# Moving the next batch tile's embedding transposes and layout copies into the current tile, with the dense slot moved to the end of the gathered slots

A Trainium2 kernel in raw Bass, reviewed for correctness before it was run.

## The reference

~~~python
import numpy as np
import jax
import jax.numpy as jnp
def _softmax(x, axis=-1):
    return jax.nn.softmax(x, axis=axis)
def _gelu(x):
    return jax.nn.gelu(x, approximate=True)
def _silu(x):
    return jax.nn.silu(x)
def _sigmoid(x):
    return jax.nn.sigmoid(x)
def _layernorm(x, axis=-1, eps=1e-05):
    m = jnp.mean(x, axis=axis, keepdims=True)
    v = jnp.var(x, axis=axis, keepdims=True)
    return (x - m) / jnp.sqrt(v + eps)
def _scatter_add(tgt, idx, src, axis=0):
    return tgt.at[idx].add(src)
def _segment_sum(src, seg, n):
    return jax.ops.segment_sum(src, seg, n)
kernel_name = 'mk_dlrm_tower_d1_rec_r8_52d903'
def setup_inputs(seed: int=0):
    np.random.seed(seed)
    _w = jnp.asarray
    def _rec_inputs():
        import jax
        import jax.numpy as jnp
        _tk = jax.random.key(seed)
        ids = jnp.stack([jax.random.randint(jax.random.fold_in(_tk, 200 + f), (512,), 0, v, jnp.int32) for f, v in enumerate([12500, 12500, 1250, 12500, 12500, 125000, 1000, 1000, 1000, 12500, 12500, 1250, 1000, 1000, 12500, 1250, 12500, 12500, 1250, 1000, 1000, 1000, 1000, 1000, 1000, 1000])], axis=1)
        tbl_0 = 0.05 * jax.random.normal(jax.random.fold_in(_tk, 500 + 0), (12500, 128), jnp.float32)
        tbl_1 = 0.05 * jax.random.normal(jax.random.fold_in(_tk, 500 + 1), (12500, 128), jnp.float32)
        tbl_2 = 0.05 * jax.random.normal(jax.random.fold_in(_tk, 500 + 2), (1250, 128), jnp.float32)
        tbl_3 = 0.05 * jax.random.normal(jax.random.fold_in(_tk, 500 + 3), (12500, 128), jnp.float32)
        tbl_4 = 0.05 * jax.random.normal(jax.random.fold_in(_tk, 500 + 4), (12500, 128), jnp.float32)
        tbl_5 = 0.05 * jax.random.normal(jax.random.fold_in(_tk, 500 + 5), (125000, 128), jnp.float32)
        tbl_6 = 0.05 * jax.random.normal(jax.random.fold_in(_tk, 500 + 6), (1000, 128), jnp.float32)
        tbl_7 = 0.05 * jax.random.normal(jax.random.fold_in(_tk, 500 + 7), (1000, 128), jnp.float32)
        tbl_8 = 0.05 * jax.random.normal(jax.random.fold_in(_tk, 500 + 8), (1000, 128), jnp.float32)
        tbl_9 = 0.05 * jax.random.normal(jax.random.fold_in(_tk, 500 + 9), (12500, 128), jnp.float32)
        tbl_10 = 0.05 * jax.random.normal(jax.random.fold_in(_tk, 500 + 10), (12500, 128), jnp.float32)
        tbl_11 = 0.05 * jax.random.normal(jax.random.fold_in(_tk, 500 + 11), (1250, 128), jnp.float32)
        tbl_12 = 0.05 * jax.random.normal(jax.random.fold_in(_tk, 500 + 12), (1000, 128), jnp.float32)
        tbl_13 = 0.05 * jax.random.normal(jax.random.fold_in(_tk, 500 + 13), (1000, 128), jnp.float32)
        tbl_14 = 0.05 * jax.random.normal(jax.random.fold_in(_tk, 500 + 14), (12500, 128), jnp.float32)
        tbl_15 = 0.05 * jax.random.normal(jax.random.fold_in(_tk, 500 + 15), (1250, 128), jnp.float32)
        tbl_16 = 0.05 * jax.random.normal(jax.random.fold_in(_tk, 500 + 16), (12500, 128), jnp.float32)
        tbl_17 = 0.05 * jax.random.normal(jax.random.fold_in(_tk, 500 + 17), (12500, 128), jnp.float32)
        tbl_18 = 0.05 * jax.random.normal(jax.random.fold_in(_tk, 500 + 18), (1250, 128), jnp.float32)
        tbl_19 = 0.05 * jax.random.normal(jax.random.fold_in(_tk, 500 + 19), (1000, 128), jnp.float32)
        tbl_20 = 0.05 * jax.random.normal(jax.random.fold_in(_tk, 500 + 20), (1000, 128), jnp.float32)
        tbl_21 = 0.05 * jax.random.normal(jax.random.fold_in(_tk, 500 + 21), (1000, 128), jnp.float32)
        tbl_22 = 0.05 * jax.random.normal(jax.random.fold_in(_tk, 500 + 22), (1000, 128), jnp.float32)
        tbl_23 = 0.05 * jax.random.normal(jax.random.fold_in(_tk, 500 + 23), (1000, 128), jnp.float32)
        tbl_24 = 0.05 * jax.random.normal(jax.random.fold_in(_tk, 500 + 24), (1000, 128), jnp.float32)
        tbl_25 = 0.05 * jax.random.normal(jax.random.fold_in(_tk, 500 + 25), (1000, 128), jnp.float32)
        _rk = jax.random.fold_in(_tk, 7)
        r_dense_features = -0.000292821 + 1.00034 * jax.random.normal(jax.random.fold_in(_rk, 101), (512, 128), jnp.float32)
        W_top1 = 0.0405887 * jax.random.normal(jax.random.fold_in(_tk, 801), (607, 512), jnp.float32)
        W_top2 = 0.0441942 * jax.random.normal(jax.random.fold_in(_tk, 802), (512, 256), jnp.float32)
        W_top3 = 0.0625 * jax.random.normal(jax.random.fold_in(_tk, 803), (256, 1), jnp.float32)
        b_top1 = jnp.zeros((512,), jnp.float32)
        b_top2 = jnp.zeros((256,), jnp.float32)
        return (r_dense_features, ids, tbl_0, tbl_1, tbl_2, tbl_3, tbl_4, tbl_5, tbl_6, tbl_7, tbl_8, tbl_9, tbl_10, tbl_11, tbl_12, tbl_13, tbl_14, tbl_15, tbl_16, tbl_17, tbl_18, tbl_19, tbl_20, tbl_21, tbl_22, tbl_23, tbl_24, tbl_25, W_top1, b_top1, W_top2, b_top2, W_top3)
    r_dense_features, ids, tbl_0, tbl_1, tbl_2, tbl_3, tbl_4, tbl_5, tbl_6, tbl_7, tbl_8, tbl_9, tbl_10, tbl_11, tbl_12, tbl_13, tbl_14, tbl_15, tbl_16, tbl_17, tbl_18, tbl_19, tbl_20, tbl_21, tbl_22, tbl_23, tbl_24, tbl_25, W_top1, b_top1, W_top2, b_top2, W_top3 = _rec_inputs()
    def _L0_rec_setup():
        import jax, jax.numpy as jnp
        import numpy as np
        F = 26
        _TRIU_I, _TRIU_J = np.triu_indices(F + 1, k=1)
        key = jax.random.key(seed)
        k1, k2 = jax.random.split(key)
        B, D = (4096, 128)
        dense_features = jax.random.normal(k1, (B, D), dtype=jnp.float32)
        sparse_features = jax.random.normal(k2, (B, F, D), dtype=jnp.float32)
        return {'dense_features': dense_features, 'sparse_features': sparse_features}
    _L0_rec_all = _L0_rec_setup()
    _L0_rec_in = {k: v for k, v in _L0_rec_all.items() if k in ()}
    del _L0_rec_all
    return {'r_dense_features': r_dense_features, 'ids': ids, 'tbl_0': tbl_0, 'tbl_1': tbl_1, 'tbl_2': tbl_2, 'tbl_3': tbl_3, 'tbl_4': tbl_4, 'tbl_5': tbl_5, 'tbl_6': tbl_6, 'tbl_7': tbl_7, 'tbl_8': tbl_8, 'tbl_9': tbl_9, 'tbl_10': tbl_10, 'tbl_11': tbl_11, 'tbl_12': tbl_12, 'tbl_13': tbl_13, 'tbl_14': tbl_14, 'tbl_15': tbl_15, 'tbl_16': tbl_16, 'tbl_17': tbl_17, 'tbl_18': tbl_18, 'tbl_19': tbl_19, 'tbl_20': tbl_20, 'tbl_21': tbl_21, 'tbl_22': tbl_22, 'tbl_23': tbl_23, 'tbl_24': tbl_24, 'tbl_25': tbl_25, 'W_top1': W_top1, 'b_top1': b_top1, 'W_top2': W_top2, 'b_top2': b_top2, 'W_top3': W_top3}
def reference(r_dense_features, ids, tbl_0, tbl_1, tbl_2, tbl_3, tbl_4, tbl_5, tbl_6, tbl_7, tbl_8, tbl_9, tbl_10, tbl_11, tbl_12, tbl_13, tbl_14, tbl_15, tbl_16, tbl_17, tbl_18, tbl_19, tbl_20, tbl_21, tbl_22, tbl_23, tbl_24, tbl_25, W_top1, b_top1, W_top2, b_top2, W_top3):
    import jax
    import jax.numpy as jnp
    def _L0_rec_ref(dense_features, sparse_features):
        import jax, jax.numpy as jnp
        import numpy as np
        F = 26
        _TRIU_I, _TRIU_J = np.triu_indices(F + 1, k=1)
        combined = jnp.concatenate([dense_features[:, None, :], sparse_features], axis=1)
        interactions = jnp.einsum('bfd,bgd->bfg', combined, combined)
        interactions_flat = interactions[:, _TRIU_I, _TRIU_J]
        return jnp.concatenate([dense_features, interactions_flat], axis=1)
    e = jnp.stack([tbl_0[ids[:, 0]], tbl_1[ids[:, 1]], tbl_2[ids[:, 2]], tbl_3[ids[:, 3]], tbl_4[ids[:, 4]], tbl_5[ids[:, 5]], tbl_6[ids[:, 6]], tbl_7[ids[:, 7]], tbl_8[ids[:, 8]], tbl_9[ids[:, 9]], tbl_10[ids[:, 10]], tbl_11[ids[:, 11]], tbl_12[ids[:, 12]], tbl_13[ids[:, 13]], tbl_14[ids[:, 14]], tbl_15[ids[:, 15]], tbl_16[ids[:, 16]], tbl_17[ids[:, 17]], tbl_18[ids[:, 18]], tbl_19[ids[:, 19]], tbl_20[ids[:, 20]], tbl_21[ids[:, 21]], tbl_22[ids[:, 22]], tbl_23[ids[:, 23]], tbl_24[ids[:, 24]], tbl_25[ids[:, 25]]], axis=1)
    z = _L0_rec_ref(r_dense_features, e)
    z = z.reshape(z.shape[0], -1)
    h = jnp.concatenate([z, r_dense_features], axis=1)
    h = jnp.maximum(h @ W_top1 + b_top1, 0.0)
    h = jnp.maximum(h @ W_top2 + b_top2, 0.0)
    y = h @ W_top3
    return y
_drawn_inputs = setup_inputs
def setup_inputs(seed=0):
    import zlib
    import numpy as np
    out = dict(_drawn_inputs(seed))
    spreads = {'b_top1': (0.0, 0.1), 'b_top2': (0.0, 0.1)}
    factors = {}
    for name, (base, spread) in spreads.items():
        noise = np.random.default_rng([zlib.crc32(name.encode()), seed]).standard_normal(out[name].shape)
        drawn = base * np.exp(spread * noise) if base else spread * noise
        out[name] = jnp.asarray(drawn.astype(out[name].dtype))
    for name, factor in factors.items():
        out[name] = (out[name] * factor).astype(out[name].dtype)
    return out
~~~

## The kernel before

This version passed the check below.

~~~python
import concourse.bass as bass
from concourse import mybir
from contextlib import ExitStack
P = 128
NF = 26
D = 128
BATCH = 512
TILES = BATCH // P
SLOTS = NF + 1
ROWS = 32
QUADS = 4
HALF = (SLOTS - 1) // 2
Z_CHUNKS = 3
Z_RUNS = SLOTS // Z_CHUNKS
Z_ROWS = Z_RUNS * HALF
WRAP = SLOTS + HALF
H1, H2 = 512, 256
M1, M2 = H1 // P, H2 // P
OH_TABLES = 5
G_TABLES = NF - OH_TABLES
OH_ROUNDS = [3, OH_TABLES - 3]
VOCAB = 1000
CH = 8
VP = VOCAB // CH
def groups_of(n, count):
    cuts = [n * i // count for i in range(count + 1)]
    return list(zip(cuts[:-1], cuts[1:]))
GROUPS = groups_of(1 + G_TABLES, 6)
NG = len(GROUPS)
def dlrm_tower(nc, dense, ids_p, ids_t, tables, w1_pairs, w1_dense, b1, w2, b2, w3, out):
    f32, i32, u32 = mybir.dt.float32, mybir.dt.int32, mybir.dt.uint32
    ALU, ACT = mybir.AluOpType, mybir.ActivationFunctionType
    with ExitStack() as ctx:
        def sb(name, shape, dt=f32):
            return ctx.enter_context(nc.sbuf_tensor(name, shape, dt))
        def bank(name, cols=512):
            return ctx.enter_context(nc.psum_tensor(name, [P, cols], f32))
        def sem(name):
            return ctx.enter_context(nc.semaphore(name))
        ident = sb("ident", [P, P])
        row_id = sb("row_id", [P, CH])
        ids_sb = sb("ids_sb", [P, TILES, NF], i32)
        ids_bc = sb("ids_bc", [P, OH_TABLES, P], i32)
        tab_sb = sb("tab_sb", [P, OH_TABLES, CH, D])
        onehot = [sb(f"onehot{r}", [P, n, CH, P]) for r, n in enumerate(OH_ROUNDS)]
        emb = sb("emb", [P, 1 + G_TABLES, D])
        XT = sb("XT", [P, P, ROWS])
        denseT = sb("denseT", [P, P])
        Zd = sb("Zd", [P, ROWS * (WRAP + 1)])
        pairs = sb("pairs", [P, SLOTS * HALF])
        zT = sb("zT", [P, Z_CHUNKS, P])
        w1_sb = sb("w1_sb", [P, Z_CHUNKS, H1])
        w1d_sb = sb("w1d_sb", [P, 2, H1])
        w1s_sb = sb("w1s_sb", [P, H1])
        w2_sb = sb("w2_sb", [P, M1, H2])
        w3_sb = sb("w3_sb", [P, M2])
        b1_sb = sb("b1_sb", [P, M1])
        b2_sb = sb("b2_sb", [P, M2])
        h1T = sb("h1T", [P, M1, P])
        h2T = sb("h2T", [P, M2, P])
        y_row = sb("y_row", [1, BATCH])
        bank_xt = [bank("bank_xt0"), bank("bank_xt1")]
        bank_gram = bank("bank_gram", 1024)
        bank_z = bank("bank_z")
        bank_h2 = bank("bank_h2")
        bank_oh = bank("bank_oh")
        bank_ids = bank("bank_ids")
        ids_loaded = sem("ids_loaded")
        ids_bc_loaded = sem("ids_bc_loaded")
        tab_loaded = [sem(f"tab_loaded{r}") for r in range(len(OH_ROUNDS))]
        w1d_loaded = sem("w1d_loaded")
        weights_loaded = sem("weights_loaded")
        dense_loaded = sem("dense_loaded")
        gathered = [sem(f"gathered{g}") for g in range(NG)]
        consts_part = sem("consts_part")
        consts_ready = sem("consts_ready")
        pad_zeroed = sem("pad_zeroed")
        w1s_ready = sem("w1s_ready")
        transposed = sem("transposed")
        xt_ready = [sem("xt_ready0"), sem("xt_ready1")]
        ids_spread = sem("ids_spread")
        onehot_ready = sem("onehot_ready")
        picked = sem("picked")
        picked_laid = sem("picked_laid")
        gram_ready = sem("gram_ready")
        gram_spread = sem("gram_spread")
        pairs_ready = sem("pairs_ready")
        z_ready = sem("z_ready")
        zT_ready = sem("zT_ready")
        h1_sum = sem("h1_sum")
        h1_act = sem("h1_act")
        h1_dve = sem("h1_dve")
        h2_sum = sem("h2_sum")
        h2_act = sem("h2_act")
        h2_dve = sem("h2_dve")
        y_sum = sem("y_sum")
        y_ready = sem("y_ready")
        stored = sem("stored")
        R = len(OH_ROUNDS)
        oh_first = [sum(OH_ROUNDS[:r]) for r in range(R)]
        g_dmas = [hi - max(lo, 1) for lo, hi in GROUPS]
        block = ctx.enter_context(nc.Block())
        @block.sync
        def _(sp):
            def load_dense(t):
                sp.dma_start(emb[:, 0, :], dense[bass.ds(t * P, P), :]).then_inc(dense_loaded, 16)
            def load_ids_bc(t):
                src = ids_t[bass.ds(t, 1), G_TABLES:NF, :].rearrange("a f b -> a (f b)").to_broadcast((VP, OH_TABLES * P))
                sp.dma_start(ids_bc[0:VP, :, :].rearrange("p f b -> p (f b)"), src).then_inc(ids_bc_loaded, 16)
            sp.dma_start(ids_sb[:, :, :], ids_p).then_inc(ids_loaded, 16)
            load_ids_bc(0)
            load_dense(0)
            for r, n in enumerate(OH_ROUNDS):
                for k in range(oh_first[r], oh_first[r] + n):
                    sp.dma_start(tab_sb[0:VP, k, :, :],
                                 tables[G_TABLES + k].rearrange("(p c) d -> p c d", c=CH)).then_inc(tab_loaded[r], 16)
            sp.dma_start(w1d_sb[:, :, :], w1_dense.rearrange("(a p) h -> p a h", p=P)).then_inc(w1d_loaded, 16)
            sp.dma_start(w1_sb[0:Z_ROWS, :, :], w1_pairs.rearrange("(q k) h -> k q h", k=Z_ROWS)).then_inc(weights_loaded, 16)
            sp.dma_start(w2_sb[:, :, :], w2.rearrange("(k p) h -> p k h", p=P)).then_inc(weights_loaded, 16)
            sp.dma_start(b1_sb[:, :], b1).then_inc(weights_loaded, 16)
            sp.dma_start(b2_sb[:, :], b2).then_inc(weights_loaded, 16)
            sp.dma_start(w3_sb[:, :], w3).then_inc(weights_loaded, 16)
            with sp.Fori(0, TILES - 1) as t:
                sp.wait_ge(ids_spread, t * R + R)
                load_ids_bc(t + 1)
                sp.wait_ge(transposed, t * NG + 1)
                load_dense(t + 1)
            sp.wait_ge(y_ready, TILES)
            sp.dma_start(out.rearrange("b o -> o b"), y_row[:, :]).then_inc(stored, 16)
            sp.wait_ge(stored, 16)
        @block.gpsimd
        def _(pool):
            pool.memset(ident[:, :], 0.0).then_inc(consts_part, 1)
            pool.iota(row_id[:, :], pattern=[[1, CH]], base=0, channel_multiplier=CH,
                      allow_small_or_imprecise_dtypes=True).then_inc(consts_ready, 1)
            pool.wait_ge(consts_part, 1)
            pool.affine_select(out=ident[:, :], in_=ident[:, :], compare_op=ALU.not_equal, fill=1.0,
                               base=0, pattern=[[-1, P]], channel_multiplier=1).then_inc(consts_ready, 1)
            def gather_group(t, g):
                lo, hi = GROUPS[g]
                for slot in range(max(lo, 1), hi):
                    f = slot - 1
                    pool.indirect_dma_start(
                        out=emb[:, slot, :], out_offset=None, in_=tables[f][:, :],
                        in_offset=bass.IndirectOffsetOnAxis(ap=ids_sb[:, t, f:f + 1].bitcast(u32), axis=0),
                    ).then_inc(gathered[g], 16)
            pool.wait_ge(ids_loaded, 16)
            for t in range(TILES):
                for g in range(NG):
                    if t:
                        pool.wait_ge(transposed, (t - 1) * NG + g + 1)
                    gather_group(t, g)
        @block.tensor
        def _(pe):
            def pick_rows(t):
                for r, n in enumerate(OH_ROUNDS):
                    pe.wait_ge(onehot_ready, t * R + r + 1)
                    pe.wait_ge(picked_laid, t * R + r)
                    for j in range(n):
                        for c in range(CH):
                            last = nc.tensor.matmul(bank_oh[:, j * P:(j + 1) * P],
                                                    tab_sb[0:VP, oh_first[r] + j, c, :],
                                                    onehot[r][0:VP, j, c, :],
                                                    start=(c == 0), stop=(c == CH - 1))
                    last.then_inc(picked, 1)
            def tile(t, more):
                for g, (lo, hi) in enumerate(GROUPS):
                    pe.wait_ge(gathered[g], t * (16 * g_dmas[g]) + 16 * g_dmas[g])
                    if lo == 0:
                        pe.wait_ge(dense_loaded, t * 16 + 16)
                    pe.wait_ge(xt_ready[g % 2], t * (NG // 2) + g // 2)
                    for slot in range(lo, hi):
                        last = nc.tensor.transpose(bank_xt[g % 2][:, (slot - lo) * P:(slot - lo + 1) * P],
                                                   emb[:, slot, :], ident[:, :])
                    last.then_inc(transposed, 1)
                pe.wait_ge(xt_ready[0], t * (NG // 2) + NG // 2)
                pe.wait_ge(xt_ready[1], t * (NG // 2) + NG // 2)
                pe.wait_ge(picked_laid, t * R + R)
                pe.wait_ge(h1_act, t)
                pe.wait_ge(h1_dve, t)
                for i in range(P // QUADS):
                    for s in range(QUADS):
                        b = s * ROWS + i
                        last = nc.tensor.matmul(bank_gram[s * ROWS:(s + 1) * ROWS, i * ROWS:i * ROWS + SLOTS],
                                                XT[:, b, :], XT[:, b, 0:SLOTS], start=True, stop=True)
                last.then_inc(gram_ready, 1)
                if more:
                    pick_rows(t + 1)
                pe.wait_ge(pairs_ready, t + 1)
                pe.wait_ge(h2_act, t)
                for q in range(Z_CHUNKS):
                    last = nc.tensor.transpose(bank_z[0:Z_ROWS, q * P:(q + 1) * P],
                                               pairs[:, q * Z_ROWS:(q + 1) * Z_ROWS], ident[:, :])
                last.then_inc(z_ready, 1)
                pe.wait_ge(zT_ready, t + 1)
                pe.wait_ge(w1s_ready, 1)
                pe.wait_ge(weights_loaded, 16 * 5)
                for m in range(M1):
                    sums = bank_gram[:, (m // 2) * 512 + (m % 2) * P:(m // 2) * 512 + (m % 2 + 1) * P]
                    cols = slice(m * P, (m + 1) * P)
                    nc.tensor.matmul(sums, w1s_sb[:, cols], denseT[:, :], start=True, stop=False)
                    for q in range(Z_CHUNKS):
                        last = nc.tensor.matmul(sums, w1_sb[0:Z_ROWS, q, cols], zT[0:Z_ROWS, q, :],
                                                start=False, stop=(q == Z_CHUNKS - 1))
                    if m % 2:
                        last.then_inc(h1_sum, 1)
                pe.wait_ge(h1_act, t + 1)
                pe.wait_ge(h2_dve, t)
                pe.wait_ge(y_ready, t)
                for m in range(M2):
                    sums = (bank_z, bank_h2)[m][:, 0:P]
                    for k in range(M1):
                        if m == 0 and k == M1 // 2:
                            pe.wait_ge(h1_dve, t + 1)
                        last = nc.tensor.matmul(sums, w2_sb[:, k, m * P:(m + 1) * P], h1T[:, k, :],
                                                start=(k == 0), stop=(k == M1 - 1))
                    last.then_inc(h2_sum, 1)
                pe.wait_ge(h2_act, t + 1)
                pe.wait_ge(h2_dve, t + 1)
                for k in range(M2):
                    last = nc.tensor.matmul(bank_h2[0:1, 2 * P:3 * P], w3_sb[:, k:k + 1], h2T[:, k, :],
                                            start=(k == 0), stop=(k == M2 - 1))
                last.then_inc(y_sum, 1)
            for r in range(R):
                pe.wait_ge(tab_loaded[r], 16 * OH_ROUNDS[r])
            pick_rows(0)
            pe.wait_ge(consts_ready, 2)
            tile(0, True)
            with pe.Fori(1, TILES - 1) as t:
                tile(t, True)
            tile(TILES - 1, False)
        @block.vector
        def _(dve):
            def compare(t, r):
                n = OH_ROUNDS[r]
                dve.wait_ge(ids_spread, t * R + r + 1)
                for j in range(n):
                    last = nc.vector.tensor_tensor(
                        onehot[r][0:VP, j, :, :],
                        bank_ids[0:VP, j * P:(j + 1) * P].rearrange("p (a b) -> p a b", a=1).to_broadcast((VP, CH, P)),
                        row_id[0:VP, :].rearrange("p (c a) -> p c a", a=1).to_broadcast((VP, CH, P)),
                        ALU.is_equal)
                last.then_inc(onehot_ready, 1)
            def tile(t, more):
                for g in range(0, NG, 2):
                    if more and g // 2 < R:
                        dve.wait_ge(picked, t * R + g // 2 + 1)
                        compare(t + 1, g // 2)
                    lo, hi = GROUPS[g]
                    dve.wait_ge(transposed, t * NG + g + 1)
                    if lo == 0:
                        nc.vector.tensor_copy(denseT[:, :], bank_xt[0][:, 0:P])
                    nc.vector.tensor_copy(XT[:, :, lo:hi].rearrange("p b s -> p s b"),
                                          bank_xt[0][:, 0:(hi - lo) * P].rearrange("p (s b) -> p s b", b=P)
                                          ).then_inc(xt_ready[0], 1)
                dve.wait_ge(gram_ready, t + 1)
                dve.wait_ge(pairs_ready, t)
                gram = bank_gram[:, :].rearrange("p (i c) -> p c i", c=ROWS)
                zd = Zd[:, 0:ROWS * WRAP].rearrange("p (r c) -> p c r", c=WRAP)
                nc.vector.transpose(zd[:, 0:SLOTS, :], gram[:, 0:SLOTS, :])
                nc.vector.transpose(zd[:, SLOTS:WRAP, :], gram[:, 0:HALF, :]).then_inc(gram_spread, 1)
                dve.wait_ge(h1_sum, t * 2 + 2)
                for m in range(M1 // 2, M1):
                    last = nc.vector.tensor_scalar(h1T[:, m, :], bank_gram[:, 512 + (m % 2) * P:512 + (m % 2 + 1) * P],
                                                   b1_sb[:, m:m + 1], 0.0, ALU.add, ALU.max)
                last.then_inc(h1_dve, 1)
                dve.wait_ge(h2_sum, t * 2 + 2)
                nc.vector.tensor_scalar(h2T[:, 1, :], bank_h2[:, 0:P], b2_sb[:, 1:2], 0.0,
                                        ALU.add, ALU.max).then_inc(h2_dve, 1)
            nc.vector.memset(XT[:, :, SLOTS:ROWS], 0.0).then_inc(pad_zeroed, 1)
            dve.wait_ge(consts_ready, 2)
            for r in range(R):
                compare(0, r)
            dve.wait_ge(w1d_loaded, 16)
            nc.vector.tensor_tensor(w1s_sb[:, :], w1d_sb[:, 0, :], w1d_sb[:, 1, :], ALU.add).then_inc(w1s_ready, 1)
            dve.wait_ge(weights_loaded, 16 * 5)
            tile(0, True)
            with dve.Fori(1, TILES - 1) as t:
                tile(t, True)
            tile(TILES - 1, False)
        @block.scalar
        def _(act):
            def spread_ids(t, r):
                a, n = oh_first[r], OH_ROUNDS[r]
                if r == 0:
                    act.wait_ge(ids_bc_loaded, t * 16 + 16)
                act.wait_ge(onehot_ready, t * R + r)
                nc.scalar.copy(bank_ids[0:VP, 0:n * P],
                               ids_bc[0:VP, a:a + n, :].rearrange("p f b -> p (f b)")).then_inc(ids_spread, 1)
            def lay_picked(t, r):
                a, n = oh_first[r], OH_ROUNDS[r]
                act.wait_ge(picked, t * R + r + 1)
                slot = 1 + G_TABLES + a
                nc.scalar.copy(XT[:, :, slot:slot + n].rearrange("p b s -> p s b"),
                               bank_oh[:, 0:n * P].rearrange("p (s b) -> p s b", b=P)).then_inc(picked_laid, 1)
            def tile(t, more):
                for g in range(1, NG, 2):
                    if more and g // 2 < R:
                        spread_ids(t + 1, g // 2)
                    lo, hi = GROUPS[g]
                    act.wait_ge(transposed, t * NG + g + 1)
                    nc.scalar.copy(XT[:, :, lo:hi].rearrange("p b s -> p s b"),
                                   bank_xt[1][:, 0:(hi - lo) * P].rearrange("p (s b) -> p s b", b=P)
                                   ).then_inc(xt_ready[1], 1)
                if more:
                    for r in range(R):
                        lay_picked(t + 1, r)
                act.wait_ge(gram_spread, t + 1)
                act.wait_ge(z_ready, t)
                nc.scalar.copy(pairs[:, :].rearrange("p (j s) -> p j s", s=HALF),
                               Zd[:, :].rearrange("p (r c) -> p r c", c=WRAP + 1)[:, 0:SLOTS, 1:1 + HALF]
                               ).then_inc(pairs_ready, 1)
                act.wait_ge(z_ready, t + 1)
                nc.scalar.copy(zT[0:Z_ROWS, :, :].rearrange("p q b -> p (q b)"),
                               bank_z[0:Z_ROWS, 0:Z_CHUNKS * P]).then_inc(zT_ready, 1)
                act.wait_ge(h1_sum, t * 2 + 1)
                for m in range(M1 // 2):
                    last = nc.scalar.activation(h1T[:, m, :], bank_gram[:, m * P:(m + 1) * P], ACT.Relu,
                                                bias=b1_sb[:, m:m + 1])
                last.then_inc(h1_act, 1)
                act.wait_ge(h2_sum, t * 2 + 1)
                nc.scalar.activation(h2T[:, 0, :], bank_z[:, 0:P], ACT.Relu, bias=b2_sb[:, 0:1]).then_inc(h2_act, 1)
                act.wait_ge(y_sum, t + 1)
                nc.scalar.copy(y_row[:, bass.ds(t * P, P)], bank_h2[0:1, 2 * P:3 * P]).then_inc(y_ready, 1)
            for r in range(R):
                spread_ids(0, r)
            act.wait_ge(pad_zeroed, 1)
            for r in range(R):
                lay_picked(0, r)
            act.wait_ge(weights_loaded, 16 * 5)
            tile(0, True)
            with act.Fori(1, TILES - 1) as t:
                tile(t, True)
            tile(TILES - 1, False)
def pair_rows():
    order = []
    for j in range(SLOTS):
        for step in range(1, HALF + 1):
            a, b = sorted((j, (j + step) % SLOTS))
            order.append(D + a * (2 * SLOTS - a - 1) // 2 + (b - a - 1))
    return order
def kernel(**inputs):
    import numpy as np
    import concourse.bacc as bacc
    from concourse import mybir as mb
    from concourse.bass_utils import run_bass_kernel_spmd
    ids = np.asarray(inputs["ids"])
    w1 = np.asarray(inputs["W_top1"])
    n_pairs = SLOTS * HALF
    laid = {
        "dense": np.asarray(inputs["r_dense_features"]),
        "ids_p": ids.reshape(TILES, P, NF).transpose(1, 0, 2),
        "ids_t": ids.reshape(TILES, P, NF).transpose(0, 2, 1),
        "w1_pairs": w1[np.array(pair_rows())],
        "w1_dense": np.concatenate([w1[0:D], w1[D + n_pairs:]]),
        "b1": np.asarray(inputs["b_top1"]).reshape(M1, P).transpose(),
        "w2": np.asarray(inputs["W_top2"]),
        "b2": np.asarray(inputs["b_top2"]).reshape(M2, P).transpose(),
        "w3": np.asarray(inputs["W_top3"]).reshape(M2, P).transpose(),
    }
    for f in range(NF):
        laid[f"tbl_{f}"] = np.asarray(inputs[f"tbl_{f}"])
    nc = bacc.Bacc("TRN2", target_bir_lowering=False, num_devices=1)
    arrays, args = {}, {}
    for name, a in laid.items():
        a = np.ascontiguousarray(a)
        arrays[f"in_{name}"] = a
        args[name] = nc.dram_tensor(f"in_{name}", a.shape, mb.dt.from_np(a.dtype), kind="ExternalInput").ap()
    out = nc.dram_tensor("out_y", (BATCH, 1), mb.dt.float32, kind="ExternalOutput").ap()
    tables = [args.pop(f"tbl_{f}") for f in range(NF)]
    dlrm_tower(nc, tables=tables, out=out, **args)
    result = run_bass_kernel_spmd(nc, [arrays], core_ids=[0])
    return result.results[0]["out_y"]
~~~

## The change

The kernel runs a DLRM tower over four tiles of 128 batch rows. The change pipelines across tiles: once tile t's gram matmuls have read `XT`, TensorE transposes the gathered rows of tile t+1 in six groups, and VectorE and ScalarE lay them into `XT` while tile t's MLP is still running. Tile 0's groups move into a prologue. The dense features move from slot 0 to slot 21, so that `denseT` is overwritten only by the last group, after tile t's first layer has used it; `pair_rows` permutes the weight rows to match.

~~~diff
--- before.py
+++ after.py
@@ -18,8 +18,10 @@
 M1, M2 = H1 // P, H2 // P
 OH_TABLES = 5
 G_TABLES = NF - OH_TABLES
 OH_ROUNDS = [3, OH_TABLES - 3]
+DENSE_SLOT = G_TABLES
+OH_SLOT = G_TABLES + 1
 VOCAB = 1000
 CH = 8
 VP = VOCAB // CH
 def groups_of(n, count):
@@ -97,14 +99,14 @@
         y_ready = sem("y_ready")
         stored = sem("stored")
         R = len(OH_ROUNDS)
         oh_first = [sum(OH_ROUNDS[:r]) for r in range(R)]
-        g_dmas = [hi - max(lo, 1) for lo, hi in GROUPS]
+        g_dmas = [min(hi, G_TABLES) - lo for lo, hi in GROUPS]
         block = ctx.enter_context(nc.Block())
         @block.sync
         def _(sp):
             def load_dense(t):
-                sp.dma_start(emb[:, 0, :], dense[bass.ds(t * P, P), :]).then_inc(dense_loaded, 16)
+                sp.dma_start(emb[:, DENSE_SLOT, :], dense[bass.ds(t * P, P), :]).then_inc(dense_loaded, 16)
             def load_ids_bc(t):
                 src = ids_t[bass.ds(t, 1), G_TABLES:NF, :].rearrange("a f b -> a (f b)").to_broadcast((VP, OH_TABLES * P))
                 sp.dma_start(ids_bc[0:VP, :, :].rearrange("p f b -> p (f b)"), src).then_inc(ids_bc_loaded, 16)
             sp.dma_start(ids_sb[:, :, :], ids_p).then_inc(ids_loaded, 16)
@@ -122,9 +124,9 @@
             sp.dma_start(w3_sb[:, :], w3).then_inc(weights_loaded, 16)
             with sp.Fori(0, TILES - 1) as t:
                 sp.wait_ge(ids_spread, t * R + R)
                 load_ids_bc(t + 1)
-                sp.wait_ge(transposed, t * NG + 1)
+                sp.wait_ge(transposed, t * NG + NG)
                 load_dense(t + 1)
             sp.wait_ge(y_ready, TILES)
             sp.dma_start(out.rearrange("b o -> o b"), y_row[:, :]).then_inc(stored, 16)
             sp.wait_ge(stored, 16)
@@ -137,12 +139,11 @@
             pool.affine_select(out=ident[:, :], in_=ident[:, :], compare_op=ALU.not_equal, fill=1.0,
                                base=0, pattern=[[-1, P]], channel_multiplier=1).then_inc(consts_ready, 1)
             def gather_group(t, g):
                 lo, hi = GROUPS[g]
-                for slot in range(max(lo, 1), hi):
-                    f = slot - 1
+                for f in range(lo, min(hi, G_TABLES)):
                     pool.indirect_dma_start(
-                        out=emb[:, slot, :], out_offset=None, in_=tables[f][:, :],
+                        out=emb[:, f, :], out_offset=None, in_=tables[f][:, :],
                         in_offset=bass.IndirectOffsetOnAxis(ap=ids_sb[:, t, f:f + 1].bitcast(u32), axis=0),
                     ).then_inc(gathered[g], 16)
             pool.wait_ge(ids_loaded, 16)
             for t in range(TILES):
@@ -151,29 +152,29 @@
                         pool.wait_ge(transposed, (t - 1) * NG + g + 1)
                     gather_group(t, g)
         @block.tensor
         def _(pe):
-            def pick_rows(t):
-                for r, n in enumerate(OH_ROUNDS):
-                    pe.wait_ge(onehot_ready, t * R + r + 1)
-                    pe.wait_ge(picked_laid, t * R + r)
-                    for j in range(n):
-                        for c in range(CH):
-                            last = nc.tensor.matmul(bank_oh[:, j * P:(j + 1) * P],
-                                                    tab_sb[0:VP, oh_first[r] + j, c, :],
-                                                    onehot[r][0:VP, j, c, :],
-                                                    start=(c == 0), stop=(c == CH - 1))
-                    last.then_inc(picked, 1)
+            def pick_rows(t, r):
+                pe.wait_ge(onehot_ready, t * R + r + 1)
+                pe.wait_ge(picked_laid, t * R + r)
+                for j in range(OH_ROUNDS[r]):
+                    for c in range(CH):
+                        last = nc.tensor.matmul(bank_oh[:, j * P:(j + 1) * P],
+                                                tab_sb[0:VP, oh_first[r] + j, c, :],
+                                                onehot[r][0:VP, j, c, :],
+                                                start=(c == 0), stop=(c == CH - 1))
+                last.then_inc(picked, 1)
+            def transpose_group(t, g):
+                lo, hi = GROUPS[g]
+                pe.wait_ge(gathered[g], t * (16 * g_dmas[g]) + 16 * g_dmas[g])
+                if g == NG - 1:
+                    pe.wait_ge(dense_loaded, t * 16 + 16)
+                pe.wait_ge(xt_ready[g % 2], t * (NG // 2) + g // 2)
+                for slot in range(lo, hi):
+                    last = nc.tensor.transpose(bank_xt[g % 2][:, (slot - lo) * P:(slot - lo + 1) * P],
+                                               emb[:, slot, :], ident[:, :])
+                last.then_inc(transposed, 1)
             def tile(t, more):
-                for g, (lo, hi) in enumerate(GROUPS):
-                    pe.wait_ge(gathered[g], t * (16 * g_dmas[g]) + 16 * g_dmas[g])
-                    if lo == 0:
-                        pe.wait_ge(dense_loaded, t * 16 + 16)
-                    pe.wait_ge(xt_ready[g % 2], t * (NG // 2) + g // 2)
-                    for slot in range(lo, hi):
-                        last = nc.tensor.transpose(bank_xt[g % 2][:, (slot - lo) * P:(slot - lo + 1) * P],
-                                                   emb[:, slot, :], ident[:, :])
-                    last.then_inc(transposed, 1)
                 pe.wait_ge(xt_ready[0], t * (NG // 2) + NG // 2)
                 pe.wait_ge(xt_ready[1], t * (NG // 2) + NG // 2)
                 pe.wait_ge(picked_laid, t * R + R)
                 pe.wait_ge(h1_act, t)
@@ -184,9 +185,14 @@
                         last = nc.tensor.matmul(bank_gram[s * ROWS:(s + 1) * ROWS, i * ROWS:i * ROWS + SLOTS],
                                                 XT[:, b, :], XT[:, b, 0:SLOTS], start=True, stop=True)
                 last.then_inc(gram_ready, 1)
                 if more:
-                    pick_rows(t + 1)
+                    transpose_group(t + 1, 0)
+                    transpose_group(t + 1, 1)
+                    pick_rows(t + 1, 0)
+                    transpose_group(t + 1, 2)
+                    pick_rows(t + 1, 1)
+                    transpose_group(t + 1, 3)
                 pe.wait_ge(pairs_ready, t + 1)
                 pe.wait_ge(h2_act, t)
                 for q in range(Z_CHUNKS):
                     last = nc.tensor.transpose(bank_z[0:Z_ROWS, q * P:(q + 1) * P],
@@ -203,8 +209,10 @@
                         last = nc.tensor.matmul(sums, w1_sb[0:Z_ROWS, q, cols], zT[0:Z_ROWS, q, :],
                                                 start=False, stop=(q == Z_CHUNKS - 1))
                     if m % 2:
                         last.then_inc(h1_sum, 1)
+                if more:
+                    transpose_group(t + 1, 4)
                 pe.wait_ge(h1_act, t + 1)
                 pe.wait_ge(h2_dve, t)
                 pe.wait_ge(y_ready, t)
                 for m in range(M2):
@@ -214,18 +222,22 @@
                             pe.wait_ge(h1_dve, t + 1)
                         last = nc.tensor.matmul(sums, w2_sb[:, k, m * P:(m + 1) * P], h1T[:, k, :],
                                                 start=(k == 0), stop=(k == M1 - 1))
                     last.then_inc(h2_sum, 1)
+                if more:
+                    transpose_group(t + 1, 5)
                 pe.wait_ge(h2_act, t + 1)
                 pe.wait_ge(h2_dve, t + 1)
                 for k in range(M2):
                     last = nc.tensor.matmul(bank_h2[0:1, 2 * P:3 * P], w3_sb[:, k:k + 1], h2T[:, k, :],
                                             start=(k == 0), stop=(k == M2 - 1))
                 last.then_inc(y_sum, 1)
             for r in range(R):
                 pe.wait_ge(tab_loaded[r], 16 * OH_ROUNDS[r])
-            pick_rows(0)
+                pick_rows(0, r)
             pe.wait_ge(consts_ready, 2)
+            for g in range(NG):
+                transpose_group(0, g)
             tile(0, True)
             with pe.Fori(1, TILES - 1) as t:
                 tile(t, True)
             tile(TILES - 1, False)
@@ -240,31 +252,35 @@
                         bank_ids[0:VP, j * P:(j + 1) * P].rearrange("p (a b) -> p a b", a=1).to_broadcast((VP, CH, P)),
                         row_id[0:VP, :].rearrange("p (c a) -> p c a", a=1).to_broadcast((VP, CH, P)),
                         ALU.is_equal)
                 last.then_inc(onehot_ready, 1)
+            def lay_group(t, g):
+                lo, hi = GROUPS[g]
+                dve.wait_ge(transposed, t * NG + g + 1)
+                nc.vector.tensor_copy(XT[:, :, lo:hi].rearrange("p b s -> p s b"),
+                                      bank_xt[0][:, 0:(hi - lo) * P].rearrange("p (s b) -> p s b", b=P)
+                                      ).then_inc(xt_ready[0], 1)
             def tile(t, more):
-                for g in range(0, NG, 2):
-                    if more and g // 2 < R:
-                        dve.wait_ge(picked, t * R + g // 2 + 1)
-                        compare(t + 1, g // 2)
-                    lo, hi = GROUPS[g]
-                    dve.wait_ge(transposed, t * NG + g + 1)
-                    if lo == 0:
-                        nc.vector.tensor_copy(denseT[:, :], bank_xt[0][:, 0:P])
-                    nc.vector.tensor_copy(XT[:, :, lo:hi].rearrange("p b s -> p s b"),
-                                          bank_xt[0][:, 0:(hi - lo) * P].rearrange("p (s b) -> p s b", b=P)
-                                          ).then_inc(xt_ready[0], 1)
+                if more:
+                    for r in range(R):
+                        dve.wait_ge(picked, t * R + r + 1)
+                        compare(t + 1, r)
                 dve.wait_ge(gram_ready, t + 1)
                 dve.wait_ge(pairs_ready, t)
                 gram = bank_gram[:, :].rearrange("p (i c) -> p c i", c=ROWS)
                 zd = Zd[:, 0:ROWS * WRAP].rearrange("p (r c) -> p c r", c=WRAP)
                 nc.vector.transpose(zd[:, 0:SLOTS, :], gram[:, 0:SLOTS, :])
                 nc.vector.transpose(zd[:, SLOTS:WRAP, :], gram[:, 0:HALF, :]).then_inc(gram_spread, 1)
+                if more:
+                    lay_group(t + 1, 0)
+                    lay_group(t + 1, 2)
                 dve.wait_ge(h1_sum, t * 2 + 2)
                 for m in range(M1 // 2, M1):
                     last = nc.vector.tensor_scalar(h1T[:, m, :], bank_gram[:, 512 + (m % 2) * P:512 + (m % 2 + 1) * P],
                                                    b1_sb[:, m:m + 1], 0.0, ALU.add, ALU.max)
                 last.then_inc(h1_dve, 1)
+                if more:
+                    lay_group(t + 1, 4)
                 dve.wait_ge(h2_sum, t * 2 + 2)
                 nc.vector.tensor_scalar(h2T[:, 1, :], bank_h2[:, 0:P], b2_sb[:, 1:2], 0.0,
                                         ALU.add, ALU.max).then_inc(h2_dve, 1)
             nc.vector.memset(XT[:, :, SLOTS:ROWS], 0.0).then_inc(pad_zeroed, 1)
@@ -273,8 +289,10 @@
                 compare(0, r)
             dve.wait_ge(w1d_loaded, 16)
             nc.vector.tensor_tensor(w1s_sb[:, :], w1d_sb[:, 0, :], w1d_sb[:, 1, :], ALU.add).then_inc(w1s_ready, 1)
             dve.wait_ge(weights_loaded, 16 * 5)
+            for g in range(0, NG, 2):
+                lay_group(0, g)
             tile(0, True)
             with dve.Fori(1, TILES - 1) as t:
                 tile(t, True)
             tile(TILES - 1, False)
@@ -289,28 +307,33 @@
                                ids_bc[0:VP, a:a + n, :].rearrange("p f b -> p (f b)")).then_inc(ids_spread, 1)
             def lay_picked(t, r):
                 a, n = oh_first[r], OH_ROUNDS[r]
                 act.wait_ge(picked, t * R + r + 1)
-                slot = 1 + G_TABLES + a
+                slot = OH_SLOT + a
                 nc.scalar.copy(XT[:, :, slot:slot + n].rearrange("p b s -> p s b"),
                                bank_oh[:, 0:n * P].rearrange("p (s b) -> p s b", b=P)).then_inc(picked_laid, 1)
+            def lay_group(t, g):
+                lo, hi = GROUPS[g]
+                act.wait_ge(transposed, t * NG + g + 1)
+                if g == NG - 1:
+                    nc.scalar.copy(denseT[:, :], bank_xt[1][:, (DENSE_SLOT - lo) * P:(DENSE_SLOT - lo + 1) * P])
+                nc.scalar.copy(XT[:, :, lo:hi].rearrange("p b s -> p s b"),
+                               bank_xt[1][:, 0:(hi - lo) * P].rearrange("p (s b) -> p s b", b=P)
+                               ).then_inc(xt_ready[1], 1)
             def tile(t, more):
-                for g in range(1, NG, 2):
-                    if more and g // 2 < R:
-                        spread_ids(t + 1, g // 2)
-                    lo, hi = GROUPS[g]
-                    act.wait_ge(transposed, t * NG + g + 1)
-                    nc.scalar.copy(XT[:, :, lo:hi].rearrange("p b s -> p s b"),
-                                   bank_xt[1][:, 0:(hi - lo) * P].rearrange("p (s b) -> p s b", b=P)
-                                   ).then_inc(xt_ready[1], 1)
                 if more:
                     for r in range(R):
-                        lay_picked(t + 1, r)
+                        spread_ids(t + 1, r)
                 act.wait_ge(gram_spread, t + 1)
                 act.wait_ge(z_ready, t)
                 nc.scalar.copy(pairs[:, :].rearrange("p (j s) -> p j s", s=HALF),
                                Zd[:, :].rearrange("p (r c) -> p r c", c=WRAP + 1)[:, 0:SLOTS, 1:1 + HALF]
                                ).then_inc(pairs_ready, 1)
+                if more:
+                    lay_group(t + 1, 1)
+                    lay_picked(t + 1, 0)
+                    lay_picked(t + 1, 1)
+                    lay_group(t + 1, 3)
                 act.wait_ge(z_ready, t + 1)
                 nc.scalar.copy(zT[0:Z_ROWS, :, :].rearrange("p q b -> p (q b)"),
                                bank_z[0:Z_ROWS, 0:Z_CHUNKS * P]).then_inc(zT_ready, 1)
                 act.wait_ge(h1_sum, t * 2 + 1)
@@ -319,25 +342,30 @@
                                                 bias=b1_sb[:, m:m + 1])
                 last.then_inc(h1_act, 1)
                 act.wait_ge(h2_sum, t * 2 + 1)
                 nc.scalar.activation(h2T[:, 0, :], bank_z[:, 0:P], ACT.Relu, bias=b2_sb[:, 0:1]).then_inc(h2_act, 1)
+                if more:
+                    lay_group(t + 1, 5)
                 act.wait_ge(y_sum, t + 1)
                 nc.scalar.copy(y_row[:, bass.ds(t * P, P)], bank_h2[0:1, 2 * P:3 * P]).then_inc(y_ready, 1)
             for r in range(R):
                 spread_ids(0, r)
             act.wait_ge(pad_zeroed, 1)
             for r in range(R):
                 lay_picked(0, r)
+            for g in range(1, NG, 2):
+                lay_group(0, g)
             act.wait_ge(weights_loaded, 16 * 5)
             tile(0, True)
             with act.Fori(1, TILES - 1) as t:
                 tile(t, True)
             tile(TILES - 1, False)
 def pair_rows():
+    feature = list(range(1, 1 + G_TABLES)) + [0] + list(range(1 + G_TABLES, SLOTS))
     order = []
     for j in range(SLOTS):
         for step in range(1, HALF + 1):
-            a, b = sorted((j, (j + step) % SLOTS))
+            a, b = sorted((feature[j], feature[(j + step) % SLOTS]))
             order.append(D + a * (2 * SLOTS - a - 1) // 2 + (b - a - 1))
     return order
 def kernel(**inputs):
     import numpy as np
~~~

## The check

The check is the build for the chip, then a run in the instruction-level simulator with its race detector on. The run must end, and the outputs must be finite and agree with the reference within bounds. The ways it can end:

A. it passes
B. a data race: two accesses to the same memory (SBUF, PSUM or DRAM) that nothing orders, a PSUM bank conflict among them
C. a semaphore race: a wait that different increments can meet, or an increment or clear that is not ordered with a wait and can change what the wait sees
D. deadlock or hang: instructions wait on each other for ever, whether the build finds the cycle, the simulator stops, or the run times out
E. NaN or inf turns up in an output or on the way
F. wrong values: finite, but they differ from the reference by more than the check allows
G. a read of memory that was never written or still holds another tile's data, or an access out of bounds
H. the build refuses the kernel: no space, an operand or instruction that the hardware rules do not allow, or a check of the builder such as low-precision accumulation
I. the chip stops the program with an error

## The review, before the run

The numbers used below are `GROUPS` = (0,3),(3,7),(7,11),(11,14),(14,18),(18,22), `NG` = 6, `R` = 2 and `g_dmas` = 3,4,4,3,4,3. Dense is slot 21, in group 5. The one-hot tables fill slots 22 to 26.

**`denseT`, the riskiest buffer.** It is now written by ScalarE in `lay_group(t + 1, 5)`, inside tile t. That copy waits for `transposed` >= 6(t+1)+6. TensorE issues `transpose_group(t + 1, 5)` after tile t's first-layer matmuls and its h2 matmuls, so the last read of the old `denseT` is complete. The copy carries no increment, but the `XT` copy after it on the same in-order engine increments `xt_ready[1]`. Tile t+1 waits for `xt_ready[1]` >= 3(t+1)+3 before any use. `h1_act` already relies on the same idiom. The source columns 384:512 are slot 21 relative to `lo` = 18.

**`XT`.** VectorE's writes for t+1 follow `dve.wait_ge(gram_ready, t + 1)`. ScalarE's writes follow `gram_spread` t+1 and `transposed` or `picked`, all later than the gram matmuls. The pad memset reaches TensorE through `pad_zeroed` and then `picked_laid`. The engines write disjoint slots.

**`bank_xt`.** Each transposed group waits for `xt_ready[g % 2]` >= 3t + g//2, so the previous group in that bank has been copied out. Four slots fill exactly 512 columns.

**`emb`.** The gather for t+1 waits for `transposed` >= 6t+g+1. The dense load now waits for 6t+6, which matches its move to group 5. Increments still come in the order 0 to 5, so no count can be met by the wrong group. `gathered[g]` and `dense_loaded` have only one tile in flight.

**Deadlock, over one trip.**
- After gram, groups 0 and 1 need, beside their own gathers, which wait only for tile t's transposes, just `xt_ready` of tile t, which has already been waited for.
- `pick_rows(t + 1, 0)` needs `onehot_ready` 2t+3. VectorE produces it at the top of its tile from ScalarE's `spread_ids`, also at the top. Those two alternate without a cycle.
- Group 2 needs `lay_group(t + 1, 0)`, which follows the VectorE gram transposes.
- `pick_rows(t + 1, 1)` needs `lay_picked(t + 1, 0)`. ScalarE reaches it after the pairs copy and group 1, and both are already possible.
- Beside its own gathers, group 3 needs only group 1's copy. `z_ready` then follows from `pairs_ready`.
- Group 4 needs group 2's copy, which VectorE makes before it waits for `h1_sum`.
- Group 5 needs group 3's copy and dense t+1. SP can load that once tile t's group 5 is transposed, which happened in tile t-1 or the prologue.
- SP's later wait does not hold up ids: `load_ids_bc(t + 1)` sits behind `transposed` >= 6t, long since met.

**Prologue and last trip.** Tile 0's groups run in the prologue on all three engines. Tiles 1 to 3 are prepared in trips 0, 1 and 2. `tile(TILES - 1, False)` prepares nothing. Each engine lays three groups per tile.

**Other PSUM banks.** `bank_oh` is guarded by `picked_laid`, `bank_ids` by `onehot_ready`, and `bank_z` by `zT_ready` and `h2_act`. `bank_h2` is guarded by `h2_dve` and `y_ready`. `bank_gram` is guarded by `pairs_ready`, `h1_act` and `h1_dve`. The inserted transposes touch only `bank_xt` and fall between closed accumulation groups.

**One-hot buffers.** `compare(t + 1, r)` overwrites `onehot[r]` after `picked` >= 2t+r+1. This wait is unchanged.

**Order of features.** `feature` is 1..21, then 0, then 22..26, giving 27 entries. Slot f holds table f (combined index f+1), slot 21 is dense, and slot 22+k holds table 21+k. The gram is symmetric, so sorting the mapped pair picks the right row of `W_top1`. The `Zd` diagonal read is unchanged and tops out at 1079 of 1280 written columns.

**Build.** Tensors, PSUM (eight banks) and semaphores are unchanged. Waits on `t + 1` expressions were already used in the loops.

Least trust: `denseT`, because its writer changed engine and the old value is overwritten within the tile that reads it. The order of transposes closes that.

Chances: A 92%, B 2%, C 1%, D 2%, E 0.5%, F 1%, G 0.5%, H 1%, I 0%.

Forecast: A.

## The result

The version passed the check.

## Why

No version with one of these orderings left out was run. The explanation below is therefore read from the code, and the two passing runs agree with it. The slips named are "not run".

**`denseT`.** It has one copy, and `nc.tensor.matmul(sums, w1s_sb[:, cols], denseT[:, :], start=True, stop=False)` reads it in every tile. Its next value is written inside the same `tile(t, more)`. What protects it is the order on TensorE: `transpose_group(t + 1, 5)` stands after the first-layer and h2 matmuls. ScalarE copies only after `act.wait_ge(transposed, t * NG + g + 1)`, which is 6(t+1)+6 for group 5. In the other direction, the next tile's TensorE code starts by waiting for `xt_ready[1]` at 3(t+1)+3, which the `XT` copy after the `denseT` copy raises. Had dense stayed in slot 0, VectorE would have laid group 0 before `dve.wait_ge(h1_sum, t * 2 + 2)`. The new `denseT` could then have landed ahead of the read.

**`emb` slot 21.** The dense reload moved with its slot: `sp.wait_ge(transposed, t * NG + NG)`. The old threshold, 6t+1, proves only that group 0 of tile t was transposed. Slot 21 would then have been rewritten with nothing ordering the write after group 5's read.

**Gather counts.** `g_dmas = [min(hi, G_TABLES) - lo for lo, hi in GROUPS]` gives 3, 4, 4, 3, 4, 3. The old formula would give 2 for group 0, a wait satisfied too early. It would give 4 for group 5: a wait for 64 where tile 0's three gathers deliver 48. Tile 1's gather for that group waits for group 5's transposes, so TensorE would wait for ever.

**`XT` and `bank_xt`.** VectorE writes the next tile's columns after `dve.wait_ge(gram_ready, t + 1)`. ScalarE writes after `act.wait_ge(gram_spread, t + 1)`. Both are after the gram matmuls. `pe.wait_ge(xt_ready[g % 2], t * (NG // 2) + g // 2)` makes each transposed group wait for the previous copy out of its bank.

**Deadlock.** On TensorE, `transpose_group(t + 1, 2)` stands before the matmuls that raise `h1_sum`, and it needs VectorE's copy of group 0. On VectorE, `lay_group(t + 1, 0)` stands before the wait for `h1_sum`, so the copy can happen. With those two VectorE lines exchanged, TensorE would wait for the copy and VectorE for the sum. Likewise `lay_picked(t + 1, 0)` stands before `act.wait_ge(z_ready, t + 1)`, because `pick_rows(t + 1, 1)` precedes the z transposes.

**Values.** `feature` lists 1 to 21, then 0, then 22 to 26, which is the new slot order. The gram is symmetric, so sorting the mapped pair selects the right row of `W_top1`. The old mapping would have given finite, wrong outputs.

The evidence does not settle whether every wait is needed, or whether the overlap saves time.

## On a chip

The pass leaves the speed on a chip open; no timing is shown. The copy into `denseT` has no increment of its own and relies on the later `XT` copy's increment on ScalarE. The Trainium skill's PSUM page states that ScalarE's queue is strict FIFO and that an increment fires when its own instruction completes, but nothing shown measures this pair of copies on silicon.

## The review in hindsight

The forecast was right. The deciding step was naming `denseT` as the riskiest buffer and closing it in both directions: `transpose_group(t + 1, 5)` follows the last matmul that reads the old value, and the next tile's `xt_ready[1]` wait follows the new write. The list of waits over one trip then settled deadlock inside the loop with real thresholds.

One gap is real though harmless. For the prologue's groups the review gave one sentence, "Tile 0's groups run in the prologue on all three engines", and the prologue's waits were not walked for deadlock. They do close. VectorE's `compare(0, r)` alternates with ScalarE's `spread_ids(0, r)`, and neither needs TensorE. VectorE then reaches `lay_group(0, 0)` after `dve.wait_ge(weights_loaded, 16 * 5)`, a wait that needs only SP's loads. ScalarE reaches `lay_group(0, 1)` after both `lay_picked(0, r)`. TensorE runs `pick_rows(0, r)` before its group transposes. No cycle arises.

## What to carry to other kernels

When work for the next tile is moved into the current one, list every single-copy buffer it writes, and find the line that puts the current tile's last read before that write. When a slot changes group, follow it through the reload threshold, the per-group DMA count and any weight permutation. For each moved wait, check that its producer stands, in its own engine's order, before any wait that depends on the waiter.
